# A change to a kernel

A Trainium2 kernel in raw Bass. Each change is traced through the code before it is run; then its result is given, and at the end why.

## The inputs

The reference program's inputs, by name, type and shape:

~~~text
x: float32 [16, 64, 64, 128]
L0_conv_wf0: float32 [128, 128]
L0_conv_uf0: float32 [128, 128]
L0_conv_bf0: float32 [128]
L0_conv_wf1: float32 [128, 128]
L0_conv_uf1: float32 [128, 128]
L0_conv_bf1: float32 [128]
L0_conv_wi: float32 [128, 128]
L0_conv_ui: float32 [128, 128]
L0_conv_bi: float32 [128]
L0_conv_wo: float32 [128, 128]
L0_conv_uo: float32 [128, 128]
L0_conv_bo: float32 [128]
L0_conv_wc: float32 [128, 128]
L0_conv_uc: float32 [128, 128]
L0_conv_bc: float32 [128]
L1_attn_gamma: float32 [128]
L1_attn_beta: float32 [128]
L1_attn_w_qkv: float32 [128, 384]
L1_attn_w_out: float32 [128, 128]
L1_attn_b_out: float32 [128]
L1_attn_conv_w: float32 [8, 1, 33, 1]
L1_ffn_W: float32 [128, 128]
L1_ffn_V: float32 [128, 128]
L1_ffn_gamma: float32 [128]
L1_ffn_beta: float32 [128]
~~~

## The kernel

This version passes the check below. Parts that the changes do not touch are left out, as marked.

~~~python
from contextlib import ExitStack
import concourse.bass as bass
from concourse import mybir
F32 = mybir.dt.float32
BF16 = mybir.dt.bfloat16
ALU = mybir.AluOpType
ACT = mybir.ActivationFunctionType
AX = mybir.AxisListType
P = 128
B = 16
G = 64
C = 128
TOK = G * G
NT = TOK // P
SETS = 2
LANES = B // SETS
CHAINS = 2
# ... lines 18 to 22 left out
STEPS = 192
SLOT = G + 1
# ... lines 25 to 29 left out
    def sb(self, name, shape, dt=F32):
        return self.ctx.enter_context(self.nc.sbuf_tensor(name, shape, dt))
    def ps(self, name, shape, dt=F32):
        return self.ctx.enter_context(self.nc.psum_tensor(name, shape, dt))
    def sem(self, name):
        return self.ctx.enter_context(self.nc.semaphore(name))
def strided(start, dims):
    return bass.AP(tensor=start.tensor, offset=start.offset, ap=[start.ap[0], *dims])
def make_identity(pool, ident, sem):
    pool.memset(ident[:, :], 0.0).then_inc(sem, 1)
# ... lines 40 to 46 stand in the diff
        xin = [m.sb(f"gn_x{s}", [P, NT, C]) for s in range(SETS)]
        D = [m.sb(f"gn_skew{q}", [P, STEPS * G]) for q in range(DB)]
        ident = m.sb("gn_ident", [P, P])
        avg = m.sb("gn_avg", [P, P])
        stats = [m.sb(f"gn_stats{k}", [P, 8, 6]) for k in range(2)]
        mv = m.sb("gn_mv", [P, 2])
        gmean = m.sb("gn_gmean", [P, 1])
        dev = m.sb("gn_dev", [P, 1])
        spread = m.sb("gn_spread", [P, 1])
        veps = m.sb("gn_veps", [P, 1])
        rstd = m.sb("gn_rstd", [P, 1])
        minus_half = m.sb("gn_minus_half", [P, 1])
# ... lines 59 to 74 stand in the diff
            return strided(D[q][:, (PERIOD * s + 4 * k) * G:(PERIOD * s + 4 * k) * G + 1],
                           [[G, 4], [G + 1, G], [G * NT, 2]])
        def image(q, s):
            return strided(D[q][:, PERIOD * s * G:PERIOD * s * G + 1], [[G + 1, G], [G, G]])
        block = ctx.enter_context(nc.Block())
        @block.sync
        def _(sp):
            for k in range(NK):
                lane, s = k // SETS, k % SETS
                if k >= SETS:
                    sp.wait_ge(s_turned, 8 * (k - 1))
                sp.dma_start(xin[s][:, :, :], x[8 * s + lane].rearrange("(p n) c -> p n c", n=NT)).then_inc(s_load[s], 16)
        @block.gpsimd
        def _(pool):
            make_identity(pool, ident, s_const)
            pool.memset(avg[:, :], 1.0 / GN_GROUP).then_inc(s_const, 1)
            pool.wait_ge(s_const, 3)
            v = avg[:, :].rearrange("p (g k) -> p g k", k=GN_GROUP)
            pool.affine_select(out=v, in_=v, compare_op=ALU.is_ge, fill=0.0, base=0,
                               pattern=[[-GN_GROUP, P // GN_GROUP], [0, GN_GROUP]],
                               channel_multiplier=1).then_inc(s_const, 1)
            pool.wait_ge(s_const, 4)
            pool.affine_select(out=v, in_=v, compare_op=ALU.is_ge, fill=0.0, base=GN_GROUP - 1,
                               pattern=[[GN_GROUP, P // GN_GROUP], [0, GN_GROUP]],
                               channel_multiplier=-1).then_inc(s_const, 1)
            pool.memset(minus_half[:, :], -0.5).then_inc(s_const, 1)
            for q in range(1, DB):
                pool.memset(D[q][:, :], 0.0).then_inc(s_const, 1)
            pool.wait_ge(s_const, 6)
            for k in range(NK):
                lane, s = k // SETS, k % SETS
                pool.wait_ge(s_vec, VS * k + 5)
                pool.tensor_tensor(rstd[:, :], veps[:, :], minus_half[:, :], ALU.pow).then_inc(s_pool, 1)
                if s == SETS - 1:
                    pool.wait_ge(s_vec, VS * (k + 1))
                    pool.dma_start(skew[lane], D[lane % DB][:, :]).then_inc(s_store[lane % DB], 16)
            for q in range(DB):
                pool.wait_ge(s_store[q], 16 * len(range(q, LANES, DB)))
        @block.tensor
        def _(pe):
            pe.wait_ge(s_const, 5)
            def mean_of_groups(k):
                pe.wait_ge(s_vec, VS * k + 1)
                nc.tensor.matmul(group[:, 0:1], avg[:, :], mv[:, 0:1], start=True, stop=True).then_inc(s_group, 1)
            def spread_of_groups(k):
                pe.wait_ge(s_vec, VS * k + 4)
                nc.tensor.matmul(group[:, 0:1], avg[:, :], spread[:, :], start=True, stop=True).then_inc(s_group, 1)
# ... lines 122 to 138 left out
        def _(act):
            for k in range(NK):
                lane, s = k // SETS, k % SETS
                if lane == 0:
                    act.wait_ge(s_clear, 1)
                elif lane < DB:
                    act.wait_ge(s_const, 6 + lane)
                elif s == 0:
                    act.wait_ge(s_store[lane % DB], 16 * (lane // DB))
                for g in range(8):
                    act.wait_ge(s_stats, 8 * k + g + 1)
                    nc.scalar.copy(chunk(lane % DB, s, g), turned[(8 * k + g) % TB][:, :, :].rearrange("c n (i h) -> c n i h", h=2)
                                   ).then_inc(s_copied, 1)
        @block.vector
        def _(dve):
            nc.vector.memset(D[0][:, :], 0.0).then_inc(s_clear, 1)
            def sums(k, g):
                dve.wait_ge(s_turned, 8 * k + g + 1)
                nc.vector.bn_stats(stats[k % 2][:, g, :], turned[(8 * k + g) % TB][:, :, :].rearrange("c n t -> c (n t)")).then_inc(s_stats, 1)
            def centre(k):
                dve.wait_ge(s_group, 2 * k + 1)
                nc.vector.tensor_copy(gmean[:, :], group[:, 0:1]).then_inc(s_vec, 1)
                dve.wait_ge(s_vec, VS * k + 2)
                nc.vector.tensor_tensor(dev[:, :], mv[:, 0:1], gmean[:, :], ALU.subtract).then_inc(s_vec, 1)
                dve.wait_ge(s_vec, VS * k + 3)
                nc.vector.scalar_tensor_tensor(out=spread[:, :], in0=dev[:, :], scalar=dev[:, 0:1], in1=mv[:, 1:2],
                                               op0=ALU.mult, op1=ALU.add).then_inc(s_vec, 1)
            def variance(k):
                dve.wait_ge(s_group, 2 * k + 2)
                nc.vector.tensor_scalar(veps[:, :], group[:, 0:1], EPS, None, ALU.add).then_inc(s_vec, 1)
            def normalise(k):
                lane, s = k // SETS, k % SETS
                dve.wait_ge(s_pool, k + 1)
                nc.vector.scalar_tensor_tensor(out=shift[:, :], in0=gmean[:, :], scalar=-1.0, in1=rstd[:, :],
                                               op0=ALU.mult, op1=ALU.mult).then_inc(s_vec, 1)
                dve.wait_ge(s_vec, VS * k + 6)
                dve.wait_ge(s_copied, 8 * (k + 1))
                nc.vector.tensor_scalar(image(lane % DB, s), image(lane % DB, s), rstd[:, 0:1], shift[:, 0:1],
                                        ALU.mult, ALU.add).then_inc(s_vec, 1)
            for k in range(NK):
# ... lines 179 to 183 left out
                        variance(k - 1)
                    if k and g == 4:
                        normalise(k - 1)
                dve.drain()
                nc.vector.bn_aggr(mv[:, :], stats[k % 2][:, :, :]).then_inc(s_vec, 1)
# ... lines 189 to 194 stand in the diff
    last = min(G, (pair + 1) * 2 * WIN)
    return first, last
def rows_at(t):
    return (min(max(0, (t - PERIOD * (SETS - 1) - G + 1) // GRAIN * GRAIN), G - LEAST_DOWN),
            min(G, max(LEAST_UP, (t // GRAIN + 1) * GRAIN)))
# ... lines 200 to 205 left out
HEADS, DH, LM = 8, 16, 64
SEG = TOK // LM
PAIRS_H = HEADS // 2
GT = 4
# ... lines 210 to 221 left out
def fill_masks(pool, R, sem):
    make_identity(pool, R.ident, sem)
    mask = R.head_mask[:, :, :]
# ... lines 225 to 231 left out
VROW = HEADS * (DH + 1)
QUAD = 32
PIECE = 16 * SLOT
class Lead:
    CONST, SEL, HEAD = 12, 5, 5
    def __init__(self, m, sems):
# ... lines 238 to 242 left out
        self.half = m.sb("a_half", [P, 2, GT])
# ... lines 244 to 250 left out
        self.s_hid_rest = {k: sems.sem(f"a_hid{k}") for k in range(self.HEAD, 8)}
        self.s_xin = [sems.sem(f"a_xin{k}") for k in range(4)]
    def load_hidden(self, sp, hidden, i, piece):
        size = min(PIECE, LSTM_RUN - PIECE * piece)
        sp.dma_start(self.hid[:, PIECE * piece:PIECE * piece + size],
                     hidden[i % LANES, :, bass.ds((i // LANES) * (PERIOD * SLOT) + PIECE * piece, size)]
                     ).then_inc(self.s_hid if piece < self.HEAD else self.s_hid_rest[piece], 16)
# ... lines 258 to 260 left out
    def fill_constants(self, pool, R):
        s = self.s
        fill_masks(pool, R, s["const"])
        pool.memset(self.half[:, :, :], -0.5).then_inc(s["const"], 1)
# ... lines 265 to 275 left out
        pool.wait_ge(s["sel"], self.SEL)
JOINT = (0, 1, PAIRS - 2, PAIRS - 1)
SPLIT0, SPLIT1 = 2 * 2 * WIN, (PAIRS - 2) * 2 * WIN
HALF = G // 2
FIRST = WIN // 2
LEAST = 12
def joint_rows(t):
    return (0, t + 1) if t < SPLIT0 else (t - PERIOD * (SETS - 1) - G + 1, G)
def lstm_phase(nc, sems, R, A, skew, hidden, weights, biases, x, wqkv, gamma, beta):
    W = ["wf0", "wf1", "wc", "wi", "wo"]
    U = ["uf0", "uf1", "uc", "ui", "uo"]
    BI = ["bf0", "bf1", "bc", "bi", "bo"]
    with ExitStack() as ctx:
        m = Memory(nc, ctx)
        hw = [m.sb(f"l_h{q}", [C, LANES, WIN, SLOT]) for q in range(2)]
        w = {n: m.sb("l_" + n, [C, C]) for n in W + U}
        bias = {n: m.sb("l_" + n, [C, 1]) for n in BI}
# ... lines 293 to 302 left out
        lanes = [slice(LPC * c, LPC * c + LPC) for c in range(CHAINS)]
        raw = [[m.ps(f"l_p{n}{k}", [C, 512]) for n in ("f", "c", "io")] for k in range(2)]
        def bank_of(k, g, lanes_in_bank):
            which, half = ((0, 0), (0, 1), (1, 0), (2, 0), (2, 1))[g]
            return raw[k][which][:, :].rearrange("c (a l i) -> c a l i", a=2, l=lanes_in_bank)[:, half]
        banks = [[bank_of(c, g, LPC) for g in range(5)] for c in range(CHAINS)]
        wide = [[bank_of(e, g, LANES) for g in range(5)] for e in range(2)]
        s_w = sems.sem("l_weights")
        s_u = sems.sem("l_recurrent")
        s_init = sems.sem("l_init")
        s_clear = sems.sem("l_clear")
        s_x = [[sems.sem(f"l_x{c}{q}") for q in range(2)] for c in range(CHAINS)]
        s_st = [[sems.sem(f"l_store{c}{q}") for q in range(2)] for c in range(CHAINS)]
# ... lines 316 to 321 left out
        def sizes(like, u):
# ... lines 323 to 326 left out
            return slice(r0, r1), slice(r0 + 1, r1 + 1)
        def streamed(t):
            r0, r1 = joint_rows(t)
            r0, r1 = (r0, max(r1, LEAST)) if t < SPLIT0 else (min(r0, G - LEAST), r1)
            return slice(r0, r1), slice(r0 + 1, r1 + 1)
        def folded(rows):
            return slice(rows.start % HALF, rows.start % HALF + rows.stop - rows.start)
        def runs():
            looped = [p for p in range(PAIRS) if rows_of(p) == (0, G)
                      and all(cleared_row(t) == t - G for t in range(2 * WIN * p, 2 * WIN * (p + 1)))]
            lo, hi = looped[0], looped[-1] + 1
# ... lines 338 to 363 left out
        def _(sp):
            def load_part(c, k0, k1, sem):
                sp.dma_start(xw[0][:, lanes[c], k0:k1, :].rearrange("c l t g -> c l (t g)"),
                             skew[c * LPC:(c + 1) * LPC, :, k0 * G:k1 * G].rearrange("l c g -> c l g")).then_inc(sem, 16)
            for c in range(CHAINS):
                load_part(c, 0, FIRST, s_w)
            for n in W:
                sp.dma_start(w[n][:, :], weights[n]).then_inc(s_w, 16)
            for c in range(CHAINS):
                load_part(c, FIRST, WIN, s_x[c][0])
            def load(p, q, c):
                sp.dma_start(xw[q][:, lanes[c], :, :].rearrange("c l t g -> c l (t g)"),
                             skew[c * LPC:(c + 1) * LPC, :, bass.ds((2 * p + q) * WIN * G, WIN * G)]
                             .rearrange("l c g -> c l g")).then_inc(s_x[c][q], 16)
# ... lines 378 to 385 left out
            def joint(p):
                for q in range(2):
                    for c in range(CHAINS):
# ... lines 389 to 391 left out
                        elif p:
# ... lines 393 to 396 left out
            sp.dma_start(A.w[:, :], wqkv).then_inc(A.s["w"], 16)
            sp.dma_start(A.gam[:, :], gamma.rearrange("(p a) -> p a", a=1)).then_inc(A.s["w"], 16)
            sp.dma_start(A.bet[:, :], beta.rearrange("(p a) -> p a", a=1)).then_inc(A.s["w"], 16)
            for q in range(2):
                sp.wait_ge(s_st[0][q], 16 * (PAIRS - 2))
            for piece in range(8):
                A.load_hidden(sp, hidden, 0, piece)
            for c in range(3):
                A.load_x(sp, x, 0, c)
        @block.gpsimd
        def _(pool):
            pool.memset(zero[:, :], 0.0).then_inc(s_init, 1)
            pool.memset(hw[0][:, :, :, :], 0.0).then_inc(s_init, 1)
            pool.wait_ge(s_init, 2)
            A.fill_constants(pool, R)
            def store(p, q, c):
                pool.dma_start(hidden[c * LPC:(c + 1) * LPC, :, bass.ds((2 * p + q) * WIN * SLOT, WIN * SLOT)]
                               .rearrange("l c g -> c l g"),
                               hw[q][:, lanes[c], :, :].rearrange("c l t g -> c l (t g)")).then_inc(s_st[c][q], 16)
# ... lines 416 to 428 left out
        def _(pe):
            pe.wait_ge(s_w, 16 * (5 + CHAINS))
            pe.wait_ge(s_u, 16 * 10)
            pe.wait_ge(s_clear, 3)
            def body(p, like):
                for u in range(2 * WIN):
# ... lines 435 to 437 left out
                    for c in range(CHAINS):
                        if k == 0:
                            pe.wait_ge(s_x[c][q], 16 * p + 16)
# ... lines 441 to 452 left out
                        up, left = hprev[:, :, rows], hprev[:, :, slots]
# ... lines 454 to 457 left out
                        nc.tensor.matmul(banks[c][1][:, :, rows], w[U[1]][:, :], left, start=False, stop=True,
# ... lines 459 to 465 left out
            def joint(p):
                for u in range(2 * WIN):
# ... lines 468 to 470 left out
                    at = folded(rows)
                    bank = wide[t % 2]
# ... lines 473 to 487 left out
                    up, left = hprev[:, :, rows], hprev[:, :, slots]
# ... lines 489 to 549 left out
        def _(dve):
# ... lines 551 to 555 left out
            def body(p, like):
                for u in range(2 * WIN):
# ... lines 558 to 560 left out
                    for c in range(CHAINS):
                        at = lanes[c]
                        n, a = cells(c, t), 6 * steps(c, t)
                        up, left, mix, th = keep_up[:, at, rows], keep_left[:, at, rows], fresh[:, at, rows], tanhc[:, at, rows]
# ... lines 565 to 601 left out
            def joint(p):
                for u in range(2 * WIN):
# ... lines 604 to 607 left out
                    up, left, mix = keep_up[:, :, rows], keep_left[:, :, rows], fresh[:, :, rows]
# ... lines 609 to 636 left out
def landmark_phase(nc, sems, R, A, s_st, x, hidden, xnt, tokens, vals):
    with ExitStack() as ctx:
# ... lines 639 to 644 left out
        half, coef, plus, one, m3, sel = A.half, A.coef, A.plus, A.one, A.m3, A.sel
        s_hid, s_hid_rest, s_xin, HEAD = A.s_hid, A.s_hid_rest, A.s_xin, A.HEAD
# ... lines 647 to 673 left out
        L = m.ps("a_l", [P, 512])
# ... lines 675 to 681 left out
        SET, CONST, SEL, CTX = 12, A.CONST, A.SEL, 3
# ... lines 683 to 705 left out
        def before(p, c, k=1):
# ... lines 707 to 801 left out
        def _(pe):
# ... lines 803 to 805 left out
            def turn_hidden(i, c):
# ... lines 807 to 810 left out
                for k in range(GT):
                    mt = nc.tensor.transpose(turn[:, k, :], hrow[c % 2][:, P * k:P * k + P], R.ident[:, :])
                mt.then_inc(s["ht"], 1)
            def turn_normed(i, c):
                wait(pe, "xn", nth(i, c))
                wait(pe, "add", min(nth(i, c) + 1, NG * B))
                for k in range(GT):
                    mt = nc.tensor.transpose(turn[:, k, :], xn[:, k, :], R.ident[:, :])
# ... lines 819 to 823 left out
            def values(i, c):
                wait(pe, "kc", nth(i, c))
                for k in range(GT):
                    mt = nc.tensor.matmul(proj[:, P * k:P * k + P], xnT[c % 4][:, P * k:P * k + P], w[:, 2 * C:3 * C],
# ... lines 828 to 834 left out
            def landmark_scores(i, q):
                wait(pe, "set", SET * i + 4)
                for g in range(PAIRS_H):
                    mt = nc.tensor.matmul(L[:, P + LM * g:P + LM * g + LM], qbd[q][:, P * g:P * g + P], kl[:, :], start=True, stop=True)
# ... lines 839 to 851 left out
            def scores(i, c, q):
# ... lines 853 to 861 left out
                for k in range(GT):
                    at = 512 * c + P * k
# ... lines 864 to 868 left out
            def weigh(i, c, q):
# ... lines 870 to 872 left out
                for k in range(GT):
                    for h in range(2):
                        for g in range(PAIRS_H):
                            at = VROW * (GT * c + k) + (DH + 1) * (2 * g + h)
# ... lines 877 to 992 left out
        def _(dve):
# ... lines 994 to 999 left out
                nc.vector.tensor_tensor(t[c % 2][:, :, :], turn[:, :, :], xin[c % 4][:, :, :], ALU.add).then_inc(s["add"], 1)
# ... lines 1001 to 1009 left out
            def landmark_sums(i, c):
# ... lines 1011 to 1013 left out
                at = slice(512 // SEG * c, 512 // SEG * (c + 1))
# ... lines 1015 to 1051 left out
            def score_shift(i, q):
                wait(dve, "lm", 3 * i + 3)
                nc.vector.tensor_scalar(m3row[q][:, :], L[:, 0:P], -1.0, None, ALU.mult).then_inc(s["set"], 1)
# ... lines 1055 to 1057 left out
            def context(i):
# ... lines 1059 to 1062 left out
                nc.vector.tensor_tensor(R.ctx[:, bass.ds(i, 1), :, :].rearrange("p a g d -> p (a g) d"), split[:, :, 0:DH],
                                        den[:, :].unsqueeze(2).broadcast_to([P, PAIRS_H, DH]), ALU.mult).then_inc(s["ctx"], 1)
# ... lines 1065 to 1095 left out
                    merge_maxima(p - 1)
            each_period(dve, slot)
            keep_context(B - 1)
            context(B - 1)
PINV_ITERS = 6
# ... lines 1101 to 1106 stand in the diff
CONST = 11
class Early:
    def __init__(self, m, sems):
        self.w = m.sb("o_wq", [C, C])
        self.wo = m.sb("o_wo", [C, C])
# ... lines 1112 to 1123 left out
        self.half = m.sb("o_half", [P, GT])
# ... lines 1125 to 1133 left out
    def load_base(self, sp, tokens, b, c):
        sp.dma_start(self.bs[c % 4][:, :, :], tokens[b, 512 * c:512 * c + 512, :].rearrange("(n p) c -> p n c", p=P)
                     ).then_inc(self.s_bl[c % 4], 16)
    def load_v(self, sp, vals, b, half, piece):
        for side in range(2):
            row = 2048 * half + 512 * piece + LM * side
            sp.dma_start(self.v[half][side][:, GT * piece:GT * piece + GT, :],
                         vals[b, row:row + 512, :].rearrange("(n p) c -> p n c", p=P)).then_inc(self.s_v[half], 16)
# ... lines 1142 to 1151 stand in the diff
        cmax = m.sb("i_cmax", [P, NCH])
        top = m.sb("i_top", [P, 2])
        tops = m.sb("i_tops", [P, 2])
        prod = m.sb("i_prod", [P, 1])
        inv = m.sb("i_inv", [P, 1])
        bank = [m.ps(f"i_bank{k}", [P, PCH, LM]) for k in range(4)]
        wide = [[m.ps(f"i_wide{k}{h}", [P, PCH // 2, 2, LM]) for h in range(2)] for k in range(2)]
        s_const = sems.sem("i_const")
        s_norm = sems.sem("i_norm")
        s_col = sems.sem("i_col")
        s_all = sems.sem("i_all")
        zeros = m.sb("i_zeros", [P, HEADS, BAND])
        s_band = sems.sem("i_band")
# ... lines 1165 to 1181 stand in the diff
                sp.dma_start(dst, src).then_inc(E.s["w"], 16)
            sp.dma_start(E.bout[:, :], b_out.rearrange("(a c) -> a c", a=1).broadcast_to([P, C])).then_inc(E.s["w"], 16)
            for c in range(4):
                E.load_tokens(sp, xnt, 0, c)
            sp.wait_ge(s_const, 1)
            sp.dma_start(band.rearrange("h p c -> p h c"), zeros[:, :, :]).then_inc(s_band, 16)
            sp.wait_ge(s_band, 16)
            for h in range(HEADS):
                diagonals = bass.AP(tensor=band.tensor, offset=band.offset + h * P * BAND + EDGE - TAPS // 2,
                                    ap=[[BAND + 1, P], [1, TAPS]])
                sp.dma_start(diagonals, taps[h:h + 1, :].broadcast_to([P, TAPS])).then_inc(s_band, 16)
            for row in (0, EDGE + TOK):
                sp.dma_start(vals[:, row:row + EDGE, :].rearrange("b p c -> p b c"),
# ... lines 1195 to 1205 stand in the diff
            pool.memset(halves[:, :], 0.0).then_inc(s_const, 1)
            pool.wait_ge(s_const, 2)
            for h in HEAD:
                pool.memset(halves[h, h], 1.0).then_inc(s_const, 1)
            pool.wait_ge(s_const, 4)
            for k in range(2):
                pool.memset(E.zb[k][:, :, :], 0.0).then_inc(E.s["const"], 1)
            pool.memset(E.half[:, :], -0.5).then_inc(E.s["const"], 1)
            pool.memset(E.eps[:, :], EPS).then_inc(E.s["const"], 1)
            pool.memset(E.one[:, :], 1.0).then_inc(E.s["const"], 1)
            pool.memset(E.m1[:, :, :], 0.0).then_inc(E.s["const"], 1)
            pool.memset(E.ind[:, :, :], 0.0).then_inc(E.s["const"], 1)
            pool.wait_ge(E.s["const"], 7)
            for k in range(2):
                for h in range(2):
                    ones = DH * (1 - h)
                    pool.memset(E.zb[k][LM * h:LM * h + LM, :, ones:ones + 1], 1.0).then_inc(E.s["const"], 1)
            for g in range(PAIRS_H):
                tile = E.ind[QUAD * g:QUAD * g + QUAD, :, :]
                pool.wait_ge(E.s["const"], CONST)
                if g:
                    pool.wait_ge(E.s["mask"], g)
                pool.affine_select(out=tile, in_=tile, compare_op=ALU.not_equal, fill=1.0, base=0,
                                   pattern=[[-1, 2], [0, LM]], channel_multiplier=1).then_inc(E.s["mask"], 1)
            pool.wait_ge(E.s["mask"], PAIRS_H)
            pool.wait_ge(s_norm, 7)
            pool.partition_all_reduce(tops[:, :], top[:, :], P, RMAX).then_inc(s_all, 1)
# ... lines 1233 to 1238 stand in the diff
            for c in range(NCH):
                if c >= 4:
# ... lines 1241 to 1310 stand in the diff
            steps = 0
            def step(ins):
                nonlocal steps
                steps += 1
                ins.then_inc(s_norm, 1)
                dve.wait_ge(s_norm, steps)
            step(nc.vector.tensor_tensor(eye[1.0][:, :], R.ident[:, 0:LM], R.ident[:, LM:2 * LM], ALU.add))
            for k in (7.0, 15.0, 3.25):
                step(nc.vector.tensor_scalar(eye[k][:, :], eye[1.0][:, :], k, None, ALU.mult))
            step(nc.vector.tensor_reduce(rsum[:, :], x, AX.X, ALU.add))
            step(nc.vector.tensor_reduce(top[:, 0:1], rsum[:, :], AX.X, ALU.max))
            for c in range(NCH):
                dve.wait_ge(s_x, c + 1)
                nc.vector.tensor_reduce(cmax[:, c:c + 1], flat(bank[c % 4][:, :, :]), AX.X, ALU.max).then_inc(s_col, 1)
            dve.wait_ge(s_col, NCH)
            step(nc.vector.tensor_reduce(top[:, 1:2], cmax[:, :], AX.X, ALU.max))
# ... lines 1327 to 1345 stand in the diff
                taken = R.ident[:, DH * (1 - h):P:QUAD]
                nc.vector.tensor_reduce(E.keep[h][:, :], taken, AX.X, ALU.add).then_inc(E.s["keep"], 1)
                dve.wait_ge(E.s["keep"], 2 * h + 1)
                nc.vector.tensor_scalar(E.keep[h][:, :], E.keep[h][:, :], -1.0, 1.0, ALU.mult, ALU.add).then_inc(E.s["keep"], 1)
            dve.wait_ge(s_z, 1)
            for q in range(2):
                nc.vector.tensor_copy(c3[:, 32 * q:32 * q + 32, :].rearrange("p n d -> p (n d)"),
                                      flat(bank[q][:, :, :])).then_inc(s_z, 1)
def output_phase(nc, sems, R, E, xnt, tokens, vals, recips, t2, wx, wx_stats):
    with ExitStack() as ctx:
        m = Memory(nc, ctx)
        w, wo, fw, bout, bands, v, xnT, bs = E.w, E.wo, E.fw, E.bout, E.bands, E.v, E.xnT, E.bs
        kb_lp, pair_mask, zb, keep, ind, m1, half, eps, one = E.kb_lp, E.pair_mask, E.zb, E.keep, E.ind, E.m1, E.half, E.eps, E.one
# ... lines 1359 to 1386 left out
        names = """merge conv convc qm qc ql lp max mt neg s1 exp pv denc pvc rec att ct add wo res
                   loss scaled based bn pow z zt ztc wxm wxc fst stats""".split()
        s = {n: sems.sem("o_" + n) for n in names}
        s.update(E.s)
        s_band, s_v, s_xl, s_bl = E.s_band, E.s_v, E.s_xl, E.s_bl
# ... lines 1392 to 1394 left out
        s_t2 = [sems.sem(f"o_t2st{k}") for k in range(2)]
# ... lines 1396 to 1414 left out
        def at(b, c):
# ... lines 1416 to 1418 left out
        def _(sp):
            def load_tokens(b, c):
                E.load_tokens(sp, xnt, b, c)
            def load_base(b, c):
                E.load_base(sp, tokens, b, c)
            def load_v(b, half, piece):
                E.load_v(sp, vals, b, half, piece)
# ... lines 1426 to 1571 left out
        def _(pe):
# ... lines 1573 to 1587 left out
            def turn_maxima(b, c):
                wait(pe, "max", GT * nth(b, c))
                for k in range(GT):
                    mt = nc.tensor.transpose(bank_l[0][:, P * k:P * k + P], m1[:, k, :], R.ident[:, :])
# ... lines 1592 to 1614 left out
            def convolve(b, c, out):
                half, pair = c // GT, c % GT
# ... lines 1617 to 1625 left out
            def turn_convolved(b, c, q):
                wait(pe, "add", nth(b, c) - 1)
                wait(pe, "wxc", nth(b, c) - 3)
                for k in range(GT):
                    mt = nc.tensor.transpose(bank_y[:, P * k:P * k + P], res[q][:, GT * (c % NG) + k, :], R.ident[:, :])
                mt.then_inc(s["ct"], 1)
            def project(b, c):
                wait(pe, "add", nth(b, c))
                wait(pe, "ztc", nth(b, c) - 2)
                for k in range(GT):
                    mt = nc.tensor.matmul(bank_x[:, k, :], oT[:, P * k:P * k + P], wo[:, :], start=True, stop=True)
                mt.then_inc(s["wo"], 1)
            def turn_normed(b, c):
                wait(pe, "z", nth(b, c))
                wait(pe, "res", min(nth(b, c) + 1, B * NG))
                for k in range(GT):
                    mt = nc.tensor.transpose(bank_x[:, k, :], z[c % 2][:, k, :], R.ident[:, :])
# ... lines 1643 to 1698 left out
        def _(act):
# ... lines 1700 to 1707 left out
            def copy_convolved(b, c, q, bank):
                half, pair = c // GT, c % GT
# ... lines 1710 to 1774 left out
        def _(dve):
# ... lines 1776 to 1798 left out
            def statistics(b, c):
                wait(dve, "wxc", nth(b, c))
                nc.vector.bn_stats(fst[:, c % NG, :], wxs[c % 2][:, :]).then_inc(s["fst"], 1)
                if c % NG == NG - 1:
                    wait(dve, "fst", nth(b, c))
                    at = b - 1 if c < 0 else b
# ... lines 1805 to 1810 left out
                nc.vector.tensor_tensor(oT[:, :], att[c % 2][:, :], bank_y[:, :], ALU.add).then_inc(s["add"], 1)
# ... lines 1812 to 1860 left out
RC = 32
# ... lines 1862 to 1864 left out
PT = RC // PIECES
FILL = 384
ROUNDS = 2
def recurrence_phase(nc, sems, t2, wx, wx_stats, ffn_v_t, gamma, beta, out):
    with ExitStack() as ctx:
# ... lines 1870 to 1876 left out
        half = m.sb("f_half", [C, 1])
        rstd = m.sb("f_rstd", [C, 1])
        scale = m.sb("f_scale", [C, 1])
# ... lines 1880 to 1891 left out
        s_const = sems.sem("f_const")
# ... lines 1893 to 1895 left out
        s_t2 = [sems.sem(f"f_t2{q}") for q in range(2)]
        s_norm = sems.sem("f_norm")
# ... lines 1898 to 1959 left out
        def _(dve):
# ... lines 1961 to 1979 left out
            def add(T, q):
# ... lines 1981 to 1983 left out
                for g in range(GR):
                    dve.wait_ge(s_turn, TURN0 + GR * T + g + 1)
                    at = slice(4 * g, 4 * g + 4)
# ... lines 1987 to 1996 left out
        def _(pe):
# ... lines 1998 to 2000 left out
            def lay(T, q, k, piece):
                if piece == 0 and k == 0:
                    pe.wait_ge(s_norm, T + 1)
                at = slice(RC * k + PT * piece, RC * k + PT * piece + PT)
# ... lines 2005 to 2010 left out
            def turn(T, q, b):
# ... lines 2012 to 2014 left out
                for h in range(P // QUAD):
                    rows = slice(QUAD * h, QUAD * h + QUAD)
                    mt = nc.tensor.matmul(turned[g % 2][rows, b % 4, :], y[q][:, rows, b], ident[:, :], start=True, stop=True)
# ... lines 2018 to 2023 left out
            def body(T, q, first, last):
                for u in range(RT):
# ... lines 2026 to 2028 left out
                    for g in range(P // QUAD):
                        rows = slice(QUAD * g, QUAD * g + QUAD)
# ... lines 2031 to 2047 left out
            for piece in range(PIECES):
                lay(0, 0, 0, piece)
# ... lines 2050 to 2061 left out
WEIGHTS = ["wf0", "uf0", "bf0", "wf1", "uf1", "bf1", "wi", "ui", "bi", "wo", "uo", "bo", "wc", "uc", "bc"]
def program(nc, args, out):
    def scratch(name, shape):
        return nc.dram_tensor(name, shape, F32, kind="Internal").ap()
    skew = scratch("skew", (LANES, C, STEPS * G))
    hidden = scratch("hidden", (LANES, C, STEPS * SLOT))
    xnt = scratch("xnt", (B, C, TOK))
    tokens = scratch("tokens", (B, TOK, C))
    vals = scratch("vals", (B, TOK + 2 * EDGE, VROW))
    band = scratch("band", (HEADS, P, BAND))
    recips = scratch("recips", (HEADS, 512))
    t2 = scratch("t2", (B, TOK, C))
    wx = scratch("wx", (B, C, TOK))
    lstm = {n: args["L0_conv_" + n] for n in WEIGHTS}
# ... lines 2076 to 2082 stand in the diff
            with ExitStack() as landmark:
                A = Lead(Memory(nc, landmark), sems)
                s_st = lstm_phase(nc, sems, R, A, skew, hidden, lstm, lstm, args["x"], attn["w_qkv"], attn["gamma"], attn["beta"])
                landmark_phase(nc, sems, R, A, s_st, args["x"], hidden, xnt, tokens, vals)
            E = Early(Memory(nc, attention), sems)
            pinv_phase(nc, sems, R, E, band, xnt, tokens, vals, attn["conv_w"], attn["w_qkv"], attn["w_out"], attn["b_out"], args["L1_ffn_W"])
            output_phase(nc, sems, R, E, xnt, tokens, vals, recips, t2, wx, wx_stats)
        recurrence_phase(nc, sems, t2, wx, wx_stats, args["L1_ffn_V"], args["L1_ffn_gamma"], args["L1_ffn_beta"], out)
def kernel(**inputs):
    import numpy as np
    import concourse.bacc as bacc
    from concourse.bass_utils import run_bass_kernel_spmd
    nc = bacc.Bacc("TRN2", target_bir_lowering=False, num_devices=1)
    arrays, args = {}, {}
    for name, value in inputs.items():
# ... lines 2098 to 2100 left out
        elif name == "L1_attn_conv_w":
            a = a[:, 0, ::-1, 0]
        elif name in ("L1_ffn_W", "L1_ffn_V"):
            a = a.T
        arrays[f"in_{name}"] = np.ascontiguousarray(a)
        args[name] = nc.dram_tensor(f"in_{name}", a.shape, mybir.dt.from_np(a.dtype), kind="ExternalInput").ap()
    out = nc.dram_tensor("out", (B, TOK, C), F32, kind="ExternalOutput").ap()
    program(nc, args, out)
    r = run_bass_kernel_spmd(nc, [arrays], core_ids=[0])
    return np.asarray(r.results[0]["out"]).reshape(B, G, G, C)
~~~

## The check

Each version is built for the chip and then run in the instruction-level simulator with its race detector on. The run must end, and the outputs must be finite and agree with the reference within bounds. A version can fail by a data race, a semaphore race, a deadlock, NaN or inf, wrong values, a read of memory that it has not written, or a refusal by the build. The simulator fills memory that was never written with NaN and refuses most reads of bytes that still belong to an earlier tile.

## Change 1, to the kernel above

~~~diff
--- before.py
+++ after.py
@@ -40,7 +40,7 @@
     pool.wait_ge(sem, 1)
     pool.affine_select(out=ident[:, :], in_=ident[:, :], compare_op=ALU.not_equal, fill=1.0,
                        base=0, pattern=[[-1, P]], channel_multiplier=1).then_inc(sem, 1)
-def group_norm_phase(nc, sems, x, skew):
+def group_norm_phase(nc, x, skew):
     with ExitStack() as ctx:
         m = Memory(nc, ctx)
         TB, DB = 6, 3
@@ -59,16 +59,20 @@
         shift = m.sb("gn_shift", [P, 1])
         turned = [m.ps(f"gn_turned{k}", [P, 4, P]) for k in range(TB)]
         group = m.ps("gn_group", [P, 512])
-        s_const = sems.sem("gn_const")
-        s_clear = sems.sem("gn_clear")
-        s_load = [sems.sem(f"gn_load{s}") for s in range(SETS)]
-        s_turned = sems.sem("gn_turned")
-        s_copied = sems.sem("gn_copied")
-        s_stats = sems.sem("gn_stats")
-        s_vec = sems.sem("gn_vec")
-        s_group = sems.sem("gn_group")
-        s_pool = sems.sem("gn_pool")
-        s_store = [sems.sem(f"gn_store{q}") for q in range(DB)]
+        mine = []
+        def taken(name):
+            mine.append(nc.alloc_semaphore(name=name))
+            return mine[-1]
+        s_const = taken("gn_const")
+        s_clear = taken("gn_clear")
+        s_load = [taken(f"gn_load{s}") for s in range(SETS)]
+        s_turned = taken("gn_turned")
+        s_copied = taken("gn_copied")
+        s_stats = taken("gn_stats")
+        s_vec = taken("gn_vec")
+        s_group = taken("gn_group")
+        s_pool = taken("gn_pool")
+        s_store = [taken(f"gn_store{q}") for q in range(DB)]
         VS = 7
         NK = SETS * LANES
         def chunk(q, s, k):
@@ -189,6 +193,7 @@
             centre(NK - 1)
             variance(NK - 1)
             normalise(NK - 1)
+    nc.clear_and_free_semaphores(mine)
 PAIRS = STEPS // (2 * WIN)
 def rows_of(pair):
     first = max(0, (pair * 2 * WIN - PERIOD * (SETS - 1) - G + 1) // (2 * WIN) * (2 * WIN))
@@ -1101,6 +1106,9 @@
 NP = B * PAIRS_H
 PCH = 8
 NCH = NP // PCH
+NQ = NP // 2
+QCH = 8
+NQC = NQ // QCH
 TAPS = 33
 EDGE = 32
 BAND = P + 2 * EDGE
@@ -1142,10 +1150,11 @@
 def pinv_phase(nc, sems, R, E, band, xnt, tokens, vals, taps, wqkv, w_out, b_out, ffn_wT):
     with ExitStack() as ctx:
         m = Memory(nc, ctx)
-        xT = m.sb("i_xT", [P, NP, LM])
-        pz = m.sb("i_pz", [P, NP, 2, LM])
-        tm = m.sb("i_tm", [P, NP, LM])
-        tq = m.sb("i_tq", [P, NP, LM])
+        xT = m.sb("i_xT", [P, 2, NQ, LM])
+        pz = m.sb("i_pz", [P, 2, 2, NQ, LM])
+        other = m.sb("i_other", [P, NQ, LM])
+        tm = m.sb("i_tm", [P, 2, NQ, LM])
+        tq = m.sb("i_tq", [P, 2, NQ, LM])
         eye = {k: m.sb(f"i_eye{n}", [P, LM]) for n, k in enumerate((1.0, 7.0, 15.0, 3.25))}
         halves = m.sb("i_halves", [P, P])
         rsum = m.sb("i_rsum", [P, NP])
@@ -1165,17 +1174,36 @@
         s_x = sems.sem("i_x")
         s_xc = sems.sem("i_xc")
         s_q = sems.sem("i_q")
-        s_t = sems.sem("i_t")
+        s_first = sems.sem("i_first")
+        s_ta = sems.sem("i_ta")
+        s_tb = sems.sem("i_tb")
+        s_t2 = sems.sem("i_t2")
+        s_tq = sems.sem("i_tq")
+        s_moved = sems.sem("i_moved")
         s_pz = sems.sem("i_pz")
         s_new = sems.sem("i_new")
         s_z = sems.sem("i_z")
         block = ctx.enter_context(nc.Block())
         def flat(ap):
             return ap.rearrange("p a l -> p (a l)")
+        def both(k):
+            return eye[k][:, :].unsqueeze(1).broadcast_to([P, QCH, LM])
+        def first_product(eng, k, c, side, sem):
+            if k == 0:
+                eng.wait_ge(s_xc, 2 * NQC + 2 * c + side + 1)
+            else:
+                eng.wait_ge(s_new, 2 * NQC * (k - 1) + 2 * c + 2)
+            eng.tensor_tensor(tm[:, side, quads[c], :], both(7.0), pz[:, 0, side, quads[c], :], ALU.subtract).then_inc(sem, 1)
         x = R.attn2[:, :, :, :].rearrange("p b g l -> p (b g) l")
         c3 = R.ctx[:, :, :, :].rearrange("p b g d -> p (b g) d")
         chunk = [slice(PCH * c, PCH * c + PCH) for c in range(NCH)]
+        quads = [slice(QCH * c, QCH * c + QCH) for c in range(NQC)]
         HEAD = [slice(0, LM), slice(LM, 2 * LM)]
+        TILES = [(r, side) for side in range(2) for r in range(2)]
+        EARLY, LATE = (0, 1), (2, 3)
+        DONE = {(0, 0): 1, (0, 1): 2, (1, 0): 3, (1, 1): 4, (0, 2): 5, (0, 3): 6, (1, 2): 7, (1, 3): 8}
+        def natural(c, side):
+            return x[:, 2 * QCH * c + side:2 * QCH * (c + 1):2, :]
         @block.sync
         def _(sp):
             for dst, src in ((E.w[:, :], wqkv[:, 0:C]), (E.wo[:, :], w_out), (E.fw[:, :], ffn_wT)):
@@ -1195,11 +1223,20 @@
                              zeros[0:EDGE, 0, 0:VROW].unsqueeze(1).broadcast_to([EDGE, B, VROW])).then_inc(s_band, 16)
             sp.wait_ge(s_band, 16 * (HEADS + 3))
             sp.dma_start(E.bands[:, :, :], band[:, :, 2 * EDGE:4 * EDGE].rearrange("h p c -> p h c")).then_inc(E.s_band, 16)
-            for half in range(2):
-                for piece in range(GT):
-                    E.load_v(sp, vals, 0, half, piece)
-            for c in range(4):
-                E.load_base(sp, tokens, 0, c)
+            def move(k, c):
+                if k == 0:
+                    sp.wait_ge(s_xc, 2 * NQC + 2 * c + 2)
+                else:
+                    sp.wait_ge(s_new, 2 * NQC * (k - 1) + 2 * c + 2)
+                for side in range(2):
+                    sp.dma_start(other[HEAD[side], quads[c], :], pz[HEAD[1 - side], 0, side, quads[c], :]).then_inc(s_moved, 16)
+            for k in range(PINV_ITERS):
+                for c in range(NQC):
+                    move(k, c)
+                    if k in (1, 2):
+                        E.load_v(sp, vals, 0, k - 1, c)
+                    elif k == 3:
+                        E.load_base(sp, tokens, 0, c)
         @block.gpsimd
         def _(pool):
             pool.memset(zeros[:, :, :], 0.0).then_inc(s_const, 1)
@@ -1233,6 +1270,15 @@
             pool.wait_ge(s_all, 1)
             pool.tensor_tensor(E.kb_lp[0][:, :, :], R.head_mask[:, :, :], R.k_lm[:, 0:1, :].broadcast_to([C, HEADS, LM]), ALU.mult
                                ).then_inc(E.s["setup"], 1)
+            pool.wait_ge(s_norm, 9)
+            for c in range(NQC):
+                for side in range(2):
+                    pool.tensor_tensor(pz[:, 1, side, quads[c], :], natural(c, side),
+                                       inv[:, :].unsqueeze(2).broadcast_to([P, QCH, LM]), ALU.mult).then_inc(s_first, 1)
+                first_product(pool, 0, c, 1, s_tb)
+            for k in range(1, PINV_ITERS):
+                for c in range(NQC):
+                    first_product(pool, k, c, 1, s_tb)
         @block.tensor
         def _(pe):
             pe.wait_ge(s_const, 4)
@@ -1241,70 +1287,102 @@
                     pe.wait_ge(s_col, c - 3)
                 nc.tensor.matmul(flat(bank[c % 4][:, :, :]), halves[:, :], flat(x[:, chunk[c], :]), start=True, stop=True).then_inc(s_x, 1)
             pe.wait_ge(s_norm, 4)
-            for c in range(NCH):
-                if c < 4:
-                    pe.wait_ge(s_col, NCH + c - 3)
+            for c in range(NQC):
+                if c < 2:
+                    pe.wait_ge(s_col, NCH - 2 + 2 * c)
                 else:
-                    pe.wait_ge(s_xc, c - 3)
-                for j in range(PCH):
-                    for h in HEAD:
-                        mt = nc.tensor.matmul(bank[c % 4][h, j, :], x[h, PCH * c + j, :], eye[1.0][h, :], start=True, stop=True)
+                    pe.wait_ge(s_xc, 2 * (c - 2) + 2)
+                for j in range(QCH):
+                    for r, side in TILES:
+                        mt = nc.tensor.matmul(bank[2 * (c % 2) + r][HEAD[side], j, :], x[HEAD[r], 2 * (QCH * c + j) + side, :],
+                                              eye[1.0][HEAD[r], :], start=True, stop=True)
                 mt.then_inc(s_x, 1)
-            for c in range(NCH):
-                pe.wait_ge(s_xc, NCH + c - 3)
-                for j in range(PCH):
-                    n = PCH * c + j
-                    for h in HEAD:
-                        mt = nc.tensor.matmul(bank[c % 4][h, j, :], xT[h, n, :], xT[h, n, :], start=True, stop=True)
+            for c in range(NQC):
+                pe.wait_ge(s_xc, 2 * (c + 2) + 2)
+                for j in range(QCH):
+                    n = QCH * c + j
+                    for r, side in TILES:
+                        mt = nc.tensor.matmul(bank[2 * (c % 2) + r][HEAD[side], j, :], xT[HEAD[r], side, n, :], xT[HEAD[r], side, n, :],
+                                              start=True, stop=True)
                 mt.then_inc(s_x, 1)
-            pe.wait_ge(s_xc, 2 * NCH)
+            def product(k, c, left, sem):
+                for j in range(QCH):
+                    n = QCH * c + j
+                    for r, side in TILES:
+                        mt = nc.tensor.matmul(bank[2 * (c % 2) + r][HEAD[side], j, :], left(r, side, n), tm[HEAD[r], side, n, :],
+                                              start=True, stop=True)
+                mt.then_inc(sem, 1)
+            def first(k, c):
+                pe.wait_ge(s_ta, NQC * k + c + 1)
+                pe.wait_ge(s_tb, NQC * k + c + 1)
+                if c in LATE:
+                    pe.wait_ge(s_tq, 2 * NQC * k + 2 * (c - 2) + 2)
+                elif k:
+                    pe.wait_ge(s_tq, 2 * NQC * (k - 1) + 2 * (c + 2) + 2)
+                else:
+                    pe.wait_ge(s_xc, 2 * NQC + 2 * (c + 2) + 2)
+                product(k, c, lambda r, side, n: pz[HEAD[r], 0, side, n, :], s_q)
+            def second(k, c):
+                pe.wait_ge(s_t2, 2 * NQC * k + 2 * c + 2)
+                pe.wait_ge(s_moved, 32 * (NQC * k + c + 1))
+                product(k, c, lambda r, side, n: pz[HEAD[r], 0, side, n, :] if r == side else other[HEAD[r], n, :], s_q)
+            def third(k, c):
+                low = 1 if k == PINV_ITERS - 1 else 0
+                pe.wait_ge(s_tq, 2 * NQC * k + 2 * c + 2)
+                if k == 0:
+                    pe.wait_ge(s_first, 2 * c + 2)
+                for part in range(2):
+                    count = 2 * NQC * k + 2 * c + part + 1
+                    if count > 2:
+                        pe.wait_ge(s_new, count - 2)
+                    for j in range(QCH // 2):
+                        n = QCH * c + QCH // 2 * part + j
+                        for r, side in TILES:
+                            mt = nc.tensor.matmul(wide[part][r][HEAD[side], j, low:2, :].rearrange("p a l -> p (a l)"),
+                                                  tq[HEAD[r], side, n, :], pz[HEAD[r], low:2, side, n, :], start=True, stop=True)
+                    mt.then_inc(s_pz, 1)
             for k in range(PINV_ITERS):
-                for stage in range(2):
-                    for c in range(NCH):
-                        at = 3 * NCH * k + NCH * stage
-                        pe.wait_ge(s_t, at + NCH + c - 3 if c >= 4 else at + c + 1 + 4 * stage)
-                        if stage == 0:
-                            pe.wait_ge(s_new, 2 + NCH * k + c + 1)
-                        for j in range(PCH):
-                            n = PCH * c + j
-                            for h in HEAD:
-                                mt = nc.tensor.matmul(bank[c % 4][h, j, :], pz[h, n, 0, :], tm[h, n, :], start=True, stop=True)
-                        mt.then_inc(s_q, 1)
-                first = 1 if k == PINV_ITERS - 1 else 0
-                for c in range(NCH):
-                    pe.wait_ge(s_t, 3 * NCH * k + 2 * NCH + c + 1)
-                    pe.wait_ge(s_new, NCH * (k + 1) + c + 1)
-                    for j in range(PCH):
-                        n = PCH * c + j
-                        for h in HEAD:
-                            mt = nc.tensor.matmul(wide[c % 2][j // 4][h, j % 4, first:2, :].rearrange("p a l -> p (a l)"),
-                                                  tq[h, n, :], pz[h, n, first:2, :].rearrange("p a l -> p (a l)"),
-                                                  start=True, stop=True)
-                    mt.then_inc(s_pz, 1)
-            pe.wait_ge(s_new, 2 + NCH * (PINV_ITERS + 1))
+                for c in EARLY:
+                    first(k, c)
+                if k:
+                    for c in LATE:
+                        third(k - 1, c)
+                for c in EARLY:
+                    second(k, c)
+                for c in LATE:
+                    first(k, c)
+                for c in EARLY:
+                    third(k, c)
+                for c in LATE:
+                    second(k, c)
+            for c in LATE:
+                third(PINV_ITERS - 1, c)
+            pe.wait_ge(s_new, 2 * NQC * PINV_ITERS)
             for n in range(NP):
                 for h in HEAD:
                     out = bank[n // 32][h, n % 32 // 4, DH * (n % 4):DH * (n % 4) + DH]
-                    mt = nc.tensor.matmul(out, pz[h, n, 1, :], c3[h, n, :], start=True, stop=True)
+                    mt = nc.tensor.matmul(out, pz[h, 1, n % 2, n // 2, :], c3[h, n, :], start=True, stop=True)
             mt.then_inc(s_z, 1)
         @block.scalar
         def _(act):
-            act.sem_inc(s_new, 2)
-            for c in range(NCH):
+            for c in range(NQC):
                 act.wait_ge(s_x, NCH + c + 1)
-                nc.scalar.activation(xT[:, chunk[c], :], bank[c % 4][:, :, :], ACT.Identity).then_inc(s_xc, 1)
+                for r in range(2):
+                    nc.scalar.activation(xT[:, r, quads[c], :], bank[2 * (c % 2) + r][:, :, :], ACT.Identity).then_inc(s_xc, 1)
             act.wait_ge(s_norm, 9)
-            for c in range(NCH):
-                act.wait_ge(s_x, 2 * NCH + c + 1)
-                nc.scalar.activation(pz[:, chunk[c], 0, :], bank[c % 4][:, :, :], ACT.Identity, scale=inv[:, 0:1]).then_inc(s_xc, 1)
-                nc.scalar.activation(pz[:, chunk[c], 1, :], x[:, chunk[c], :], ACT.Identity, scale=inv[:, 0:1]).then_inc(s_new, 1)
+            for c in range(NQC):
+                act.wait_ge(s_x, NCH + NQC + c + 1)
+                for r in range(2):
+                    nc.scalar.activation(pz[:, 0, r, quads[c], :], bank[2 * (c % 2) + r][:, :, :], ACT.Identity, scale=inv[:, 0:1]
+                                         ).then_inc(s_xc, 1)
             for k in range(PINV_ITERS):
-                first = 1 if k == PINV_ITERS - 1 else 0
-                for c in range(NCH):
-                    act.wait_ge(s_pz, NCH * k + c + 1)
-                    for h in range(2):
-                        lo = PCH * c + 4 * h
-                        mc = nc.scalar.activation(pz[:, lo:lo + 4, first:2, :], wide[c % 2][h][:, :, first:2, :], ACT.Identity)
+                low = 1 if k == PINV_ITERS - 1 else 0
+                for e in range(2 * NQC):
+                    act.wait_ge(s_pz, 2 * NQC * k + e + 1)
+                    at = slice(QCH // 2 * e, QCH // 2 * (e + 1))
+                    for r in range(2):
+                        mc = nc.scalar.activation(pz[:, low:2, r, at, :],
+                                                  wide[e % 2][r][:, :, low:2, :].rearrange("p j a l -> p a j l"), ACT.Identity)
                     mc.then_inc(s_new, 1)
         @block.vector
         def _(dve):
@@ -1327,19 +1405,30 @@
             dve.wait_ge(s_all, 1)
             step(nc.vector.tensor_tensor(prod[:, :], tops[:, 0:1], tops[:, 1:2], ALU.mult))
             step(nc.vector.reciprocal(inv[:, :], prod[:, :]))
-            def both(k):
-                return eye[k][:, :].unsqueeze(1).broadcast_to([P, PCH, LM])
+            def second_product(k, c):
+                dve.wait_ge(s_q, 2 * NQC * k + DONE[0, c])
+                for r in range(2):
+                    nc.vector.tensor_tensor(tm[:, r, quads[c], :], both(15.0), bank[2 * (c % 2) + r][:, :, :], ALU.subtract
+                                            ).then_inc(s_t2, 1)
+            def last_product(k, c):
+                dve.wait_ge(s_q, 2 * NQC * k + DONE[1, c])
+                for r in range(2):
+                    nc.vector.scalar_tensor_tensor(out=tq[:, r, quads[c], :], in0=bank[2 * (c % 2) + r][:, :, :], scalar=-0.25,
+                                                   in1=both(3.25), op0=ALU.mult, op1=ALU.add).then_inc(s_tq, 1)
+            for c in EARLY:
+                first_product(nc.vector, 0, c, 0, s_ta)
             for k in range(PINV_ITERS):
-                for c in range(NCH):
-                    dve.wait_ge(s_new, 2 + NCH * k + c + 1)
-                    nc.vector.tensor_tensor(tm[:, chunk[c], :], both(7.0), pz[:, chunk[c], 0, :], ALU.subtract).then_inc(s_t, 1)
-                for c in range(NCH):
-                    dve.wait_ge(s_q, 2 * NCH * k + c + 1)
-                    nc.vector.tensor_tensor(tm[:, chunk[c], :], both(15.0), bank[c % 4][:, :, :], ALU.subtract).then_inc(s_t, 1)
-                for c in range(NCH):
-                    dve.wait_ge(s_q, 2 * NCH * k + NCH + c + 1)
-                    nc.vector.scalar_tensor_tensor(out=tq[:, chunk[c], :], in0=bank[c % 4][:, :, :], scalar=-0.25,
-                                                   in1=both(3.25), op0=ALU.mult, op1=ALU.add).then_inc(s_t, 1)
+                for c in EARLY:
+                    second_product(k, c)
+                for c in EARLY:
+                    first_product(nc.vector, k, c + 2, 0, s_ta)
+                    last_product(k, c)
+                for c in LATE:
+                    second_product(k, c)
+                for c in LATE:
+                    if k + 1 < PINV_ITERS:
+                        first_product(nc.vector, k + 1, c - 2, 0, s_ta)
+                    last_product(k, c)
             nc.vector.tensor_reduce(E.pair_mask[:, :, :], R.head_mask[:, :, :].rearrange("c (g a) l -> c a l g", a=2), AX.X, ALU.add
                                     ).then_inc(E.s["pair"], 1)
             for h in range(2):
@@ -2076,7 +2165,7 @@
     attn = {n: args["L1_attn_" + n] for n in ("gamma", "beta", "w_qkv", "w_out", "b_out", "conv_w")}
     with ExitStack() as ctx:
         sems = Memory(nc, ctx)
-        group_norm_phase(nc, sems, args["x"], skew)
+        group_norm_phase(nc, args["x"], skew)
         wx_stats = sems.sb("wx_stats", [C, B, NG * 6])
         with ExitStack() as attention:
             R = Resident(Memory(nc, attention))
~~~

### Trace

1. Hunks in diff order.
- `group_norm_phase` loses `sems`. Its semaphores come from `nc.alloc_semaphore` into `mine`, and `nc.clear_and_free_semaphores(mine)` follows the `with`.
- New constants: NQ = 32, QCH = 8, NQC = 4.
- `xT`, `pz`, `tm`, `tq` are reshaped at equal size. `other` [P, 32, 64] is new, 8 KiB per partition.
- `s_t` is replaced by `s_first`, `s_ta`, `s_tb`, `s_t2`, `s_tq` and `s_moved`. Helpers `first_product`, `natural`, `TILES` and `DONE` are added.
- SP: `move(k, c)` copies `pz` halves into `other`, with `load_v`/`load_base` interleaved.
- Pool: writes `pz[:, 1]` and `tm` side 1.
- PE: four tiles (r, side) per index, in a reordered schedule.
- Act: evacuates per r. The `act.sem_inc(s_new, 2)` is gone.
- DVE: side 0 of the first product, then the second and last products.
- `program`: the call is adjusted.

2. Layout. The transpose writes `bank[2*(c%2)+r][HEAD[side]]` from `x[HEAD[r], 2n+side]`, so `xT[HEAD[s], r, n]` holds x(r, 2n+s) transposed. The next product reads `xT[HEAD[r], side, n]`, which is x(side, 2n+r) transposed, and puts X·Xᵀ at `HEAD[side]` of bank r. `pz[HEAD[h], 0, side, n]` is therefore matrix (h, 2n+side), matching `natural(c, side)`. The first product leaves matrix (r, 2n+s) at `tm[HEAD[s], r, n]`, which is swapped. Does the second product get the matching left operand? For r == side the `pz` entry matches. For r != side it needs `pz[HEAD[1-r], 0, r, n]` on partitions `HEAD[r]`, and `other[HEAD[side], ...] <- pz[HEAD[1 - side], 0, side, ...]` supplies it. The result is natural again, `third` swaps it, and six iterations restore it for `pz[h, 1, n % 2, n // 2, :]`. The values agree.

3. PE tiles and banks. Different row tiles may not write one bank × quadrant together. The bank is indexed by r everywhere: `bank[2*(c%2)+r]`, `wide[part][r]`. Four `bank` tiles and four `wide` tiles fill the eight banks, as before. Each wide tile is 4·2·64 fp32, one bank.

4. Setup counts. Transposes c = 0, 1 wait `s_col` 6 and 8; column sums 4, 5 and 6, 7 were last in those banks, so both hold. c = 2, 3 wait `s_xc` 2 and 4, the evacuation of chunks 0 and 1. The X·Xᵀ stage waits `s_xc` 6, 8, 10, 12. The first two cover `xT` chunks 2 and 3; the last two cover `pz` chunks 0 and 1. `inv` is step 9 of `s_norm` (4 for eye, then rsum, two top, prod, inv), so the waits for 9 are right.

5. Iteration counts. PE per k issues first 0, 1; second 0, 1; first 2, 3; second 2, 3. `s_q` gives 1, 2, 3, 4, 5, 6, 7, 8, equal to `DONE`. DVE side 0 order is 0, 1, 2, 3 for k = 0, then 0, 1 of k = 1, so `s_ta >= NQC * k + c + 1` fits; Pool's `s_tb` follows the same order. `first(0, 0)` waits `s_xc` 14, covering `pz` chunk 2 in banks 0, 1. `first(k, 2)` waits `s_tq` 8k+2, chunk 0 read out. `first(1, 0)` waits `s_tq` 6, chunk 2 read out.

6. `third`: at k = 0, c = 0 the counts 1, 2 need no wait. c = 1 waits `s_new` 1, 2, freeing `wide[0]` and `wide[1]`, and Act reads `wide[e % 2]` in that parity. The final wait is 48 = 6·8. Is there a cycle? DVE's `first_product(k+1, 0)` needs `s_new` 8k+2, from `third(k, 0)`, issued before second LATE. `third(k, LATE)` comes after `first(k+1, EARLY)`, which needs only EARLY updates and last products of LATE chunks whose seconds are already issued. No cycle appears. Dropping the initial 2 on `s_new` is matched by every new wait.

7. WAR on `tm`: `first_product` at k ≥ 1 waits `s_new` 8(k-1)+2c+2, which follows third, `s_tq` and then second's read of `tm`. DVE's overwrite of Pool's side follows `s_q`, which PE raises after `s_tb`. `pz[:, 1]` is covered by `s_first` 2c+2. Pool's operands are all SBUF, as it requires.

8. `s_moved`. Each `move` issues two DMAs, `.then_inc(s_moved, 16)` each, and PE waits `pe.wait_ge(s_moved, 32 * (NQC * k + c + 1))`. Can the count for one chunk come from another chunk's transfers? SP's only gate for `move(0, 0)` is `s_xc` 10, and for `move(0, 1)` it is `s_xc` 12. Nothing on SP waits for `s_moved`. Act raises 12 without regard to the copies, so move 1's two DMAs can be issued while move 0's are still in flight. Four DMAs then share the semaphore, which can total 64.

9. The Trainium skill's DMA page says a DMA's increments come from engines that finish independently, and that with two DMAs in flight on one semaphore a wait for the first count can pass on the second's early completions. It asks for one semaphore per in-flight slot. Here 32 can be reached with, say, 28 from move 0 and 4 from move 1. `second(0, 0)` then reads `other[HEAD[r], n, :]` for quads[0] partly unwritten.

10. Does another wait order it? `second` also waits `s_t2`, which descends from `pz` and `tm`, not from the copies. SP queue order does not help: completion is not FIFO per issuing engine. The middle trip is alike: `move(2, 1)` waits `s_new` 12 and `move(2, 2)` waits 14, with only `load_v` issues between, which wait for nothing. At the last chunk, 768 is the full total and is sound; every intermediate wait is not. The kept code avoids this: `load_hidden` splits `s_hid` from a dictionary of one semaphore per later piece.

11. WAR on `other`: `move(k, c)` waits `s_new`, which follows `second(k-1, c)`. That side holds.

12. `clear_and_free_semaphores(mine)`: the LSTM phase may take these numbers, and SP at once increments `s_w`. No barrier after the clear is printed. Whether the call contains one, or which numbers are reused, is not shown, so this stays a secondary suspicion of the same kind.

13. Space: 8 KiB more, and the total cannot be formed from printed lines. The moving operand `pz[HEAD[r], low:2, side, n, :]` has 2·64 elements against an output of 128. The counts agree.

14. Weighing: arithmetic, banks and the other counters hold. The shared `s_moved` with intermediate waits is the fault on printed lines: different DMA increments can meet one wait. It should be reported as a semaphore race, ahead of any stale read it permits. The unordered clear would carry the same letter.

Verdict before the run: it fails with a semaphore race (chance of passing: 17 in 100).

### Result

The version failed with a semaphore race.

~~~text
SemaphoreRace: SP (I-1655) increments semaphore 111:l_weights from 0 to 16 but is not ordered after Pool (I-1651), which cleared it: on hardware the increment may land before that and be discarded.
~~~

## Trying a fix

Step 12 found it: Pool (I-1651) is `nc.clear_and_free_semaphores(mine)`; SP (I-1655) increments reused semaphore 111, `l_weights`. A barrier after the clear must order every engine's reuse. Steps 8 to 10's shared `s_moved` remains; one semaphore per chunk mends that.

~~~diff
--- before.py
+++ after.py
@@ -195,4 +195,5 @@
             normalise(NK - 1)
     nc.clear_and_free_semaphores(mine)
+    nc.all_engine_barrier()
 PAIRS = STEPS // (2 * WIN)
 def rows_of(pair):
@@ -1180,5 +1181,5 @@
         s_t2 = sems.sem("i_t2")
         s_tq = sems.sem("i_tq")
-        s_moved = sems.sem("i_moved")
+        s_moved = [sems.sem(f"i_moved{c}") for c in range(NQC)]
         s_pz = sems.sem("i_pz")
         s_new = sems.sem("i_new")
@@ -1230,5 +1231,5 @@
                     sp.wait_ge(s_new, 2 * NQC * (k - 1) + 2 * c + 2)
                 for side in range(2):
-                    sp.dma_start(other[HEAD[side], quads[c], :], pz[HEAD[1 - side], 0, side, quads[c], :]).then_inc(s_moved, 16)
+                    sp.dma_start(other[HEAD[side], quads[c], :], pz[HEAD[1 - side], 0, side, quads[c], :]).then_inc(s_moved[c], 16)
             for k in range(PINV_ITERS):
                 for c in range(NQC):
@@ -1325,5 +1326,5 @@
             def second(k, c):
                 pe.wait_ge(s_t2, 2 * NQC * k + 2 * c + 2)
-                pe.wait_ge(s_moved, 32 * (NQC * k + c + 1))
+                pe.wait_ge(s_moved[c], 32 * (k + 1))
                 product(k, c, lambda r, side, n: pz[HEAD[r], 0, side, n, :] if r == side else other[HEAD[r], n, :], s_q)
             def third(k, c):
~~~

The barrier puts all later increments after Pool's clear. For each chunk, `second(k, c)` waits for both copies, 32 per iteration, and the next `move` follows through `third` and `s_new`, so no uncounted increment meets the wait. Three semaphores are added, fewer than the 13 the change releases. The risks are the barrier call, which no printed line uses, and a fault later in the new phase; both look moderate. Chance of passing: 82 in 100.

The patched version passed the check.

The run confirms that `nc.all_engine_barrier()` after the clear, together with the `s_moved` split, passes; the patched version was not run on a chip. The patch cures the reported race. It gives up only a start of the LSTM phase before the clear ends, and keeps the change's releasing of numbers. The `s_moved[c]` hunks were not tested alone.

## Why change 1 failed

The rule comes from the message: an increment of a reused semaphore must be ordered after its clear. Before the change these semaphores came from `sems.sem` on the program-wide ExitStack, so none was recycled this early. A chip can be harmed: PE waits `16 * (5 + CHAINS)` = 112, exactly the seven DMAs' total, so one discarded increment would hang it (not run).

The trace in hindsight. The outcome was reached by the wrong cause: steps 8 to 10 decided on `s_moved`. Step 12 held the real pair, the clear and SP's `s_w`, but left it "a secondary suspicion".

Step 14's "is the fault on printed lines" is false as the reported one: the message names `l_weights`, in an earlier phase.

Step 3's "indexed by r everywhere" is false: the column sums use `bank[c % 4]` and the last product `bank[n // 32]`.

The `s_moved` doubt stays sound: the increments of `move(0, 1)` are ordered neither after PE's wait for 32 nor after the increments it counts. No run reached it alone. The patched version lacks it: `s_moved[c]` is waited for at `32 * (k + 1)`, and `move(k + 1, c)` follows `second(k, c)`.

Step 12 rested partly on unseen allocator and barrier behaviour. The message settles both against the change: a number was reused, and SP was not ordered after the clear.

To carry over. When a change clears and frees semaphores between phases, find on each other engine the first increment of any semaphore that may take a freed number, and require a wait or barrier that orders it after the clear. Where two races are suspected, the one that the run meets first is the likelier report.
